# A change to a kernel

A Trainium2 kernel in raw Bass. Each change is traced through the code before it is run; then its result is given, and at the end why.

## The inputs

From the reference program:

~~~python
kernel_name = 'mk_conv_preact_d2_conv_nhwc128_r4_1607e8'
~~~

The reference program's inputs, by name, type and shape:

~~~text
x: float32 [1, 96, 96, 32]
L0_conv_mask: float32 [1, 96, 96]
L0_conv_ln_gamma: float32 [32]
L0_conv_ln_beta: float32 [32]
L0_conv_w_bias: float32 [4, 32]
L0_conv_wq: float32 [4, 32, 32]
L0_conv_wk: float32 [4, 32, 32]
L0_conv_wv: float32 [4, 32, 32]
L0_conv_wg: float32 [4, 32, 32]
L0_conv_bg: float32 [4, 32]
L0_conv_wo: float32 [32, 128]
L0_conv_bo: float32 [32]
L1_conv_mask: float32 [1, 96, 96]
L1_conv_ln_in_w: float32 [32]
L1_conv_ln_in_b: float32 [32]
L1_conv_a_g_w: float32 [32, 32]
L1_conv_a_g_b: float32 [32]
L1_conv_a_p_w: float32 [32, 32]
L1_conv_a_p_b: float32 [32]
L1_conv_b_g_w: float32 [32, 32]
L1_conv_b_g_b: float32 [32]
L1_conv_b_p_w: float32 [32, 32]
L1_conv_b_p_b: float32 [32]
L1_conv_g_w: float32 [32, 32]
L1_conv_g_b: float32 [32]
L1_conv_ln_out_w: float32 [32]
L1_conv_ln_out_b: float32 [32]
L1_conv_z_w: float32 [32, 32]
L1_conv_z_b: float32 [32]
~~~

## The kernel

This version passes the check below. Parts that the changes do not touch are left out, as marked.

~~~python
from contextlib import ExitStack
import concourse.bass as bass
from concourse import mybir
N = 96
C = 32
H = 4
HD = H * C
COPIES = 4
P = 128
TOKENS = N * N
GROUP = 4
BLOCKS = N // GROUP
GN = GROUP * N
CHUNKS = 4
CB = BLOCKS // CHUNKS
BODY = 8
SLOTS = 4
GATES = 3
VALUES = 2
PW = (GATES + VALUES) * C
BANK = 512
QUADS = BLOCKS // 4
FIRST_STACK = 4
STORES = 3
EPS = 1e-5
INF = 1e9
def triangle_kernel(nc, x, mask0, gamma0, beta0, w_bias, wq, wk, wv, wg, bg, wo, bo,
# ... lines 28 to 31 left out
    ALU = mybir.AluOpType
    ACT = mybir.ActivationFunctionType
    AX = mybir.AxisListType
    ctx = ExitStack()
    with ctx:
        def sb(name, shape, dt=f32):
            return ctx.enter_context(nc.sbuf_tensor(name, shape, dt))
        def sem(name):
            return ctx.enter_context(nc.semaphore(name))
        maps = sb("maps", [N, 3, BLOCKS, GROUP, C])
        xt = maps[:, 0]
        res = sb("res", [N, BLOCKS, GROUP, C])
# ... lines 44 to 46 left out
        x_stack = sb("x_stack", [P, GROUP, BLOCKS, N], f32r)
# ... lines 48 to 61 left out
        bg_half = sb("bg_half", [HD, 1])
# ... lines 63 to 73 left out
        wa_st = sb("wa_st", [P, HD], f32r)
        wv_st = sb("wv_st", [P, HD], f32r)
        wg_st = sb("wg_st", [P, HD], f32r)
# ... lines 77 to 79 left out
        wo_t = sb("wo_t", [HD, C])
        tri_g = sb("tri_g", [P, GROUP, GATES * C])
        tri_v = sb("tri_v", [P, GROUP, VALUES * C])
        tri_z = sb("tri_z", [P, GROUP, C])
        tri_b = sb("tri_b", [P, PW + C], f32r)
        rows_hi = sb("rows_hi", [2, PW + C], f32r)
        lo_row = sb("lo_row", [2, 1])
        ones_r = sb("ones_r", [P, N], f32r)
        part = sb("part", [N, 2, CHUNKS, C])
        total = sb("total", [N, 2, C])
        chan = sb("chan", [N, 6, C])
        tok = sb("tok", [N, 6, BLOCKS, GROUP])
        u_split = sb("u_split", [P, 2, GN], f32r)
        xs = sb("xs", [P, 2, GROUP, N], f32r)
        u_st = sb("u_st", [P, 2, H, GROUP, N], f32r)
        pair_bias = sb("pair_bias", [N, H, N])
        bias_hi = sb("bias_hi", [P, H, N], f32r)
        bias_lo = sb("bias_lo", [P, 2, GROUP, H, N], f32r)
        neg_max = sb("neg_max", [N, BODY, H])
        den = sb("den", [N, BODY, H])
        rden = sb("rden", [N, BODY, H])
        probs = sb("probs", [N, SLOTS, H, N])
        probs_t = sb("probs_t", [P, 2, H, N])
        v_sb = sb("v_sb", [P, 2, GROUP, HD])
        g_sb = sb("g_sb", [HD, 2, GROUP, N])
        o_sb = sb("o_sb", [HD, 2, GROUP, N])
        gates_ab = sb("gates_ab", [N, 2, GROUP, VALUES * C])
        masked = sb("masked", [N, 2, GROUP, VALUES * C])
        SHARED = max(3 * BLOCKS * N, 2 * C * N + BLOCKS * N)
        shared = sb("shared", [P, SHARED])
        x_t = shared[:, 0:BLOCKS * N].rearrange("p (b j) -> p b j", j=N)
        x_parts = shared[:, BLOCKS * N:3 * BLOCKS * N].rearrange("p (t b j) -> p t b j", t=2, j=N)
        ab = shared[0:N, 0:2 * C * N].rearrange("k (t h i) -> k t h i", t=2, h=C)
        zn_t = shared[:, 2 * C * N:2 * C * N + BLOCKS * N].rearrange("p (b j) -> p b j", j=N)
        tn_t = zn_t
        blocks_t = square.rearrange("j b f c -> j (b f c)").rearrange("j (b c f) -> j b c f", c=C, f=GROUP)
        tri_t = xt
        mask_flat = maps[0:2 * GROUP].rearrange("p t b f c -> p (t b f c)").rearrange(
            "p (b n) -> p b n", b=BLOCKS)
        bias_t = gate_sb[0:GROUP * H].rearrange("p b f c -> p (b f c)")[:, 0:BLOCKS * N].rearrange(
            "p (b j) -> p b j", j=N)
        banks = [ctx.enter_context(nc.psum_tensor(f"bank{n}", [P, BANK], f32)) for n in range(8)]
        bank_uv = banks[0]
        bank_gy = banks[1]
        bank_t = banks[2]
        bank_o = banks[3]
        bank_s = banks[4:8]
        x_loaded = [sem(f"x_loaded{f}") for f in range(GROUP)]
        weights_loaded = sem("weights_loaded")
        weights2_loaded = sem("weights2_loaded")
        ident_zeroed = sem("ident_zeroed")
        ident_made = sem("ident_made")
        zeroed = sem("zeroed")
# ... lines 133 to 145 left out
        biased = sem("biased")
# ... lines 147 to 164 left out
        u_done = sem("u_done")
        u_hi = sem("u_hi")
        u_lo = sem("u_lo")
        staged = [sem(f"staged{n}") for n in range(2)]
        v_done = sem("v_done")
        v_ready = sem("v_ready")
        g_done = sem("g_done")
        g_ready = sem("g_ready")
        scores_done = sem("scores_done")
# ... lines 174 to 178 left out
        t_ready = sem("t_ready")
        pv_done = sem("pv_done")
        o_ready = sem("o_ready")
        y_done = sem("y_done")
        y_added = sem("y_added")
# ... lines 184 to 194 left out
        def row(v):
            return v.rearrange("(o c) -> o c", o=1)
        def need(eng, s, value):
            if not isinstance(value, int) or value > 0:
                eng.wait_ge(s, value)
        tri_weights = [a_g_w, b_g_w, g_w, a_p_w]
        tri_biases = [a_g_b, b_g_b, g_b, a_p_b, b_p_b, z_b]
        norm_rows = [gamma0, beta0, ln_in_w, ln_in_b, ln_out_w, ln_out_b]
        S_AHEAD, T_BEHIND, PV_BEHIND = 2, 3, 4
        Y_AFTER = 2 * GROUP + 1
        STEPS = N - GROUP + Y_AFTER + 2
        def live(r, m):
            return 0 <= BODY * r + m < N if isinstance(r, int) else True
        def group(r, m):
            return r * (BODY // GROUP) + m // GROUP
        def par(m):
            return (m // GROUP) % 2
        def uses(r, m):
            return r + m // BODY + 1
        def run_steps(eng, step):
            for m in range(BODY):
                step(0, m)
            with eng.Fori(1, N // BODY - 2) as r:
                for m in range(BODY):
                    step(r, m)
            for s in range(N - 2 * BODY, STEPS):
                step(s // BODY, s % BODY)
        BIAS_AFTER = 3
        STAGED = 6
        ZEROED = 4
        WEIGHT_DMAS = 16 * (9 + len(norm_rows))
# ... lines 226 to 228 left out
        def _(sp):
            for f in range(GROUP):
                sp.dma_start(xt[:, :, f, :],
                             x[0, f * BLOCKS:(f + 1) * BLOCKS].rearrange("b j c -> j b c")).then_inc(x_loaded[f], 16)
            for n, v in enumerate(norm_rows):
                sp.dma_start(norm_in[n:n + 1, :], row(v)).then_inc(weights_loaded, 16)
            sp.dma_start(mask1_in[:, :], mask1[0]).then_inc(weights2_loaded, 16)
            sp.dma_start(tri_in2[:, :], b_p_w).then_inc(weights2_loaded, 16)
            sp.dma_start(wz_in[:, :], z_w).then_inc(weights2_loaded, 16)
            for n, w in enumerate(tri_weights):
                sp.dma_start(tri_in[n * C:(n + 1) * C, :], w).then_inc(weights2_loaded, 16)
            for n, v in enumerate(tri_biases):
                sp.dma_start(rows_in[:, n * C:(n + 1) * C], row(v).to_broadcast([2, C])).then_inc(weights2_loaded, 16)
            def stack(at, blocks, done):
                for k in range(COPIES):
                    sp.dma_start(x_stack[k * C:(k + 1) * C, :, bass.ds(at, blocks), :].bitcast(f32).rearrange("c f b j -> c f (b j)"),
                                 x_parts[:, k % 2, bass.ds(at, blocks), :].rearrange("p b j -> p (b j)")).then_inc(done, 16)
            sp.wait_ge(parts_ready, FIRST_STACK // 4)
            stack(0, FIRST_STACK, stacked)
            sp.wait_ge(mask_split, 2)
            sp.wait_ge(transposed, QUADS)
            sp.wait_ge(biased, CHUNKS)
            for t in range(2):
                sp.dma_start(mask_flat[t * GROUP:(t + 1) * GROUP],
                             mask_parts[:, t].rearrange("i h k -> i (h k)")).then_inc(mask_spread, 16)
            sp.wait_ge(bias_copied, QUADS)
            for h in range(H):
                sp.dma_start(pair_bias[:, h, :], bias_t[h * GROUP:(h + 1) * GROUP]).then_inc(bias_spread, 16)
            sp.wait_ge(zeroed, ZEROED)
            def stage(g, p):
                sp.dma_start(xs[:, p].bitcast(f32),
                             x_stack[:, :, bass.ds(g, 1), :].rearrange("p f b j -> p f (b j)").bitcast(f32)
                             ).then_inc(staged[p], 16)
                sp.dma_start(bias_lo[N:N + 2, p].bitcast(f32).rearrange("t f h k -> t f (h k)"),
                             mask_flat[:, bass.ds(g, 1), :]).then_inc(staged[p], 16)
                for t, split_done in enumerate((u_hi, u_lo)):
                    sp.wait_ge(split_done, g + 1)
                    for k in (2 * t, 2 * t + 1):
                        sp.dma_start(
                            u_st[k * C:(k + 1) * C, p].bitcast(f32).rearrange("c h f k -> c h (f k)"),
                            u_split[:, t].bitcast(f32)).then_inc(staged[p], 16)
            def step_sp(r, m):
                if m % GROUP or not live(r, m + GROUP):
                    return
                g = group(r, m) + 1
                need(sp, v_done, g - 1)
                stage(g, par(m + GROUP))
                if m == 0 and live(r, BODY + GROUP * (FIRST_STACK - 2)):
                    need(sp, stacked_more, 16 * COPIES * r)
                    stack(2 * r + FIRST_STACK, 2, stacked_more)
            sp.wait_ge(stacked, 16 * COPIES)
            sp.wait_ge(mask_spread, 32)
            stage(0, 0)
            sp.wait_ge(parts_ready, QUADS)
            run_steps(sp, step_sp)
            for n in range(STORES):
                at = slice(n * BLOCKS // STORES, (n + 1) * BLOCKS // STORES)
                sp.wait_ge(out_ready, (n + 1) * QUADS // STORES)
                for f in range(GROUP):
                    sp.dma_start(out[0, f * BLOCKS:(f + 1) * BLOCKS][at].rearrange("b j c -> j b c"),
                                 square[:, at, f, :]).then_inc(stored, 16)
            sp.wait_ge(stored, 16 * STORES * GROUP)
        @block.gpsimd
        def _(pool):
# ... lines 293 to 305 left out
            for n in range(CHUNKS):
                rows = slice(n * CB, (n + 1) * CB)
                pool.tensor_tensor(res[:, rows], xt[:, rows], bo_row[:, None, None, :].to_broadcast([N, CB, GROUP, C]),
                                   ALU.add).then_inc(biased, 1)
            def normalise(r, m):
                if not live(r, m):
                    return
                pool.wait_ge(rden_ready, BODY * r + m + 1)
                pool.tensor_tensor(probs[:, m % SLOTS], probs[:, m % SLOTS],
                                   rden[:, m, :].unsqueeze(2).to_broadcast([N, H, N]),
                                   ALU.mult).then_inc(probs_ready, 1)
            run_steps(pool, normalise)
        @block.scalar
        def _(act):
# ... lines 320 to 328 left out
            def squares(k):
                need(act, summed, CHUNKS * k)
                for n in range(CHUNKS):
                    act.wait_ge(centered, CHUNKS * k + n + 1)
                    act.activation(square[:, n * CB:(n + 1) * CB], work[:, n * CB:(n + 1) * CB],
                                   ACT.Square).then_inc(squared, 1)
            def roots(k, t):
                act.wait_ge(var_ready, k + 1)
                act.activation(t[:, 2], t[:, 1], ACT.Sqrt).then_inc(root_ready, 1)
            act.wait_ge(weights_loaded, WEIGHT_DMAS)
            act.activation(wq_in[:, :, :], wq_in[:, :, :], ACT.Copy, scale=float(C) ** -0.5).then_inc(wq_scaled, 1)
            for n in range(3):
                act.wait_ge(prep_mm, n + 1)
                need(act, prep_split, n)
                act.activation(w_hi[:, :], banks[n][:, 0:HD], ACT.Copy).then_inc(prep_hi, 1)
            act.activation(w_wide[0:H], wb_in[:, :].unsqueeze(2).to_broadcast([H, C, GROUP]), ACT.Copy)
            act.activation(norm_wide[:, :, :], norm_in[:, :].unsqueeze(2).to_broadcast([6, C, GROUP]),
                           ACT.Copy).then_inc(widened, 1)
            act.wait_ge(prep_mm, 4)
            act.wait_ge(consts_made, 3)
# ... lines 349 to 351 left out
            act.activation(bg_half[:, :], bg_col[:, :], ACT.Copy, scale=0.5)
            act.activation(wo_t[:, :], banks[4][:, 0:C], ACT.Copy, scale=0.5).then_inc(prep_copied, 1)
            squares(0)
            roots(0, chan)
            act.wait_ge(weights2_loaded, WEIGHT2_DMAS)
            for n, w in enumerate((tri_in[:, :], tri_in2[:, :], wz_in[:, :])):
# ... lines 358 to 360 left out
                act.activation(w_wide[0:rows], w.unsqueeze(2).to_broadcast([rows, C, GROUP]),
                               ACT.Copy).then_inc(widened, 1)
            act.wait_ge(prep2_mm, 4)
            for f in range(GROUP):
# ... lines 365 to 368 left out
                act.activation(tri_z[:, f, :], banks[5][:, 0:C], ACT.Copy, scale=of)
            act.activation(mask1_t[:, :], banks[2][0:N, 0:N], ACT.Copy).then_inc(prep2_copied, 1)
            squares(1)
            roots(1, tok)
            act.wait_ge(prep_copied, 1)
            for b in range(QUADS + BIAS_AFTER):
                if b < QUADS:
                    act.wait_ge(transposed, b + 1)
                    act.activation(x_t[:, 4 * b:4 * b + 4, :].rearrange("p b j -> p (b j)"), banks[b % 4][:, 0:GN],
                                   ACT.Identity, scale=gb[:, 0:1], bias=gb[:, 1:2]).then_inc(x_t_ready, 1)
                if b >= BIAS_AFTER:
                    q = b - BIAS_AFTER
                    act.wait_ge(bias_mm, q + 1)
                    act.activation(bias_t[:, 4 * q:4 * q + 4, :].rearrange("p b j -> p (b j)"),
                                   banks[4 + q % 4][0:GROUP * H, 0:GN], ACT.Copy).then_inc(bias_copied, 1)
            def high_part(g, before, times):
                act.wait_ge(u_done, g + 1)
                need(act, staged[before], 16 * STAGED * times)
                act.activation(u_split[:, 0], bank_uv[:, 0:GN], ACT.Copy).then_inc(u_hi, 1)
            def step_act(r, m):
                if not live(r, m):
                    return
                s = BODY * r + m
                act.wait_ge(max_ready, s + 1)
                need(act, t_done, s + 1 - SLOTS)
                for h in range(H):
                    e = act.activation(probs[:, m % SLOTS, h], bank_s[m % 4][0:N, h * N:(h + 1) * N],
                                       ACT.Exp, bias=neg_max[:, m, h:h + 1], accum_out=den[:, m, h:h + 1])
                e.then_inc(exp_done, 1)
                if m % GROUP == 0 and live(r, m + 2 * GROUP):
                    high_part(group(r, m) + 2, par(m + GROUP), uses(r, m + GROUP))
                if m % GROUP == 3:
                    g = group(r, m)
                    act.wait_ge(g_done, g + 1)
                    need(act, o_ready, g - 1)
                    act.activation(g_sb[:, par(m)].rearrange("p i q -> p (i q)"), bank_gy[:, 0:GN], ACT.Tanh,
                                   scale=0.5, bias=bg_half[:, 0:1]).then_inc(g_ready, 1)
            high_part(0, 0, 0)
            act.wait_ge(bias_ready, 1)
            for i in range(GROUP):
                act.activation(bias_lo[0:N, 1, i], bias_lo[0:N, 0, 0].bitcast(f32), ACT.Copy).then_inc(bias_copy, 1)
            high_part(1, 0, 1)
            run_steps(act, step_act)
            squares(2)
            roots(2, chan)
            squares(3)
            roots(3, tok)
            for b in range(BLOCKS):
                act.wait_ge(proj_done, 2 * b + 1)
                need(act, ab_ready, b - 1)
                gates = banks[b % 2][0:N, 0:GATES * HD].rearrange("p (f c) -> p f c", f=GROUP)
                act.activation(gates_ab[:, b % 2], gates[:, :, 0:2 * C], ACT.Sigmoid).then_inc(gates_ready, 1)
                act.activation(gate_sb[:, b], gates[:, :, 2 * C:3 * C], ACT.Sigmoid).then_inc(gates_ready, 1)
            for b in range(C // GROUP):
                act.wait_ge(tri_done, b + 1)
                act.activation(tri_t[:, :, :, b * GROUP:(b + 1) * GROUP].rearrange("p b f h -> p h f b"),
                               banks[4 + b % 4][0:N, 0:GN].rearrange("p (h f b) -> p h f b", h=GROUP, f=GROUP),
                               ACT.Copy).then_inc(tri_copied, 1)
            squares(4)
            roots(4, tok)
        @block.vector
        def _(dve):
            chain = [0]
            def link(ins):
                chain[0] += 1
                ins.then_inc(dve_chain, 1)
                dve.wait_ge(dve_chain, chain[0])
            def split(dst, hi, src, lows):
                return dve.scalar_tensor_tensor(dst, hi.bitcast(f32), lows, src, ALU.mult, ALU.add)
# ... lines 438 to 445 left out
            dve.tensor_reduce(members[:, :], ident[:, :].rearrange("p (c f) -> p f c", f=GROUP), AX.X,
                              ALU.add).then_inc(consts_made, 1)
            dve.tensor_scalar(lo_row[:, :], ident[0:2, 1:2], -1.0, None, ALU.mult)
            link(dve.memset(ident_r[N:P, :].bitcast(f32), 0.0))
            dve.memset(ident_r[N:N + 2, :].bitcast(f32), 1.0).then_inc(consts_made, 1)
            def root_of(t, q, k, scale):
                dve.tensor_scalar(t[:, 1], q, scale, EPS, ALU.mult, ALU.add).then_inc(var_ready, 1)
                dve.wait_ge(root_ready, k + 1)
                link(dve.reciprocal(t[:, 3], t[:, 2]))
            def chunk(n):
                return slice(n * CB, (n + 1) * CB)
            def weight_stacks():
                for n, dst in enumerate((wa_st, wv_st, wg_st)):
                    dve.wait_ge(prep_hi, n + 1)
                    to = dst[:, :] if n else dst[:, :].rearrange("p (c h) -> p h c", h=H)
                    at = (lambda v: v) if n else (lambda v: v.rearrange("p (h c) -> p h c", h=H))
                    split(to, at(w_hi[:, :]), at(banks[n][:, 0:HD]), lo_w[:, 0:1]).then_inc(prep_split, 1)
                link(dve.tensor_scalar(mask_v[:, :], mask_in[:, :], -1.0, INF, ALU.add, ALU.mult))
                over_heads = mask_v[:, None, :].to_broadcast([N, H, N])
                dve.tensor_copy(mask_parts[:, 0].bitcast(f32r), over_heads).then_inc(mask_split, 1)
                dve.wait_ge(mask_split, 1)
                dve.tensor_tensor(mask_parts[:, 1].bitcast(f32r), over_heads, mask_parts[:, 0],
                                  ALU.subtract).then_inc(mask_split, 1)
            def group_norm(src, layer):
# ... lines 470 to 478 left out
                dve.tensor_reduce(total[:, 0, :], part[:, 0].rearrange("p n c -> p c n"), AX.X,
                                  ALU.add).then_inc(chan_total, 1)
                if not layer:
                    weight_stacks()
# ... lines 483 to 487 left out
                for n in range(CHUNKS):
                    dve.wait_ge(squared, CHUNKS * k + n + 1)
                    dve.tensor_reduce(part[:, 1, n, :], square[:, chunk(n)].rearrange("p b f c -> p c (b f)"),
                                      AX.X, ALU.add).then_inc(summed, 1)
                dve.wait_ge(summed, CHUNKS * (k + 1))
                dve.tensor_reduce(total[:, 1, :], part[:, 1].rearrange("p n c -> p c n"), AX.X,
                                  ALU.add).then_inc(chan_total, 1)
                dve.wait_ge(chan_mm, k + 2)
                root_of(chan, bank_s[3][0:N, 0:C], k, 1.0 / TOKENS)
                for n in range(CHUNKS):
                    link(dve.tensor_tensor(work[:, chunk(n)], work[:, chunk(n)], over_rows(chan[:, 3, :]), ALU.mult))
            def over_rows(v):
                return v[:, None, None, :].to_broadcast([N, CB, GROUP, C])
            def over_channels(v):
                return v.unsqueeze(3).to_broadcast([N, CB, GROUP, C])
            def layer_norm(src, k):
# ... lines 504 to 508 left out
                for n in range(CHUNKS):
                    dve.wait_ge(squared, CHUNKS * k + n + 1)
                    dve.tensor_reduce(tok[:, 5, chunk(n)], square[:, chunk(n)], AX.X, ALU.add).then_inc(summed, 1)
                dve.wait_ge(summed, CHUNKS * (k + 1))
                root_of(tok, tok[:, 5], k, 1.0 / C)
                for n in range(CHUNKS):
# ... lines 515 to 518 left out
            for b in range(QUADS):
                at = slice(4 * b, 4 * b + 4)
                dve.wait_ge(x_t_ready, b + 1)
                link(dve.tensor_copy(x_parts[:, 0, at, :].bitcast(f32r), x_t[:, at, :]))
                dve.tensor_tensor(x_parts[:, 1, at, :].bitcast(f32r), x_t[:, at, :], x_parts[:, 0, at, :],
                                  ALU.subtract).then_inc(parts_ready, 1)
            dve.wait_ge(weights2_loaded, WEIGHT2_DMAS)
            link(dve.tensor_copy(rows_hi[:, :], rows_in[:, :]))
            split(tri_b[0:2, :], rows_hi[:, :], rows_in[:, :], lo_row[:, 0:1]).then_inc(rows_split, 1)
            def low_part(g):
                dve.wait_ge(u_hi, g + 1)
                dve.tensor_tensor(u_split[:, 1], bank_uv[:, 0:GN], u_split[:, 0].bitcast(f32),
                                  ALU.subtract).then_inc(u_lo, 1)
            low_part(0)
            dve.wait_ge(bias_spread, 16 * H)
            dve.wait_ge(zeroed, ZEROED)
            link(dve.tensor_copy(bias_hi[0:N], pair_bias[:, :, :]))
            for i in range(GROUP):
                dve.tensor_tensor(bias_lo[0:N, 0, i], pair_bias[:, :, :], bias_hi[0:N].bitcast(f32),
                                  ALU.subtract).then_inc(bias_ready, 1)
            def minus_max(r, m):
                dve.wait_ge(scores_done, BODY * r + m + 1)
                dve.tensor_reduce(neg_max[:, m % BODY, :],
                                  bank_s[m % 4][0:N, 0:H * N].rearrange("p (h k) -> p h k", h=H),
                                  AX.X, ALU.max, negate=True).then_inc(max_ready, 1)
            def step_dve(r, m):
                s = BODY * r + m
                n = m % GROUP
                if n == 0 and live(r, m - 2 * GROUP):
                    g, p = group(r, m - 2 * GROUP), par(m)
                    dve.wait_ge(pv_done, GROUP * g + GROUP)
                    dve.wait_ge(g_ready, g + 1)
                    dve.scalar_tensor_tensor(o_sb[:, p].rearrange("p i q -> p (i q)"),
                                             g_sb[:, p].rearrange("p i q -> p (i q)"), 1.0, bank_o[:, 0:GN],
                                             ALU.add, ALU.mult).then_inc(o_ready, 1)
                if live(r, m + 1):
                    minus_max(r, m + 1)
                if n == 1 and live(r, m + 2 * GROUP):
                    low_part(group(r, m) + 2)
                if n == 3 and live(r, m):
                    g = group(r, m)
                    dve.wait_ge(v_done, g + 1)
                    need(dve, pv_done, GROUP * g - GROUP)
                    dve.tensor_copy(v_sb[0:N, par(m)].rearrange("p i c -> p (i c)"),
                                    bank_uv[0:N, :]).then_inc(v_ready, 1)
                if live(r, m - T_BEHIND):
                    dve.wait_ge(t_done, s - T_BEHIND + 1)
                    need(dve, pv_done, s - T_BEHIND - 1)
                    dve.tensor_copy(probs_t[0:N, (m - T_BEHIND) % 2].rearrange("p h q -> p (h q)"),
                                    bank_t[0:N, 0:H * N]).then_inc(t_ready, 1)
                if live(r, m - 1):
                    dve.wait_ge(exp_done, s)
                    at = (m - 1) % BODY
                    dve.reciprocal(rden[:, at, :], den[:, at, :]).then_inc(rden_ready, 1)
                if n == 2 and live(r, m - 1 - Y_AFTER):
                    g = group(r, m - 1 - Y_AFTER)
                    dve.wait_ge(y_done, g + 1)
                    dve.wait_ge(biased, CHUNKS)
                    rows = res[:, bass.ds(g, 1)].rearrange("p b f c -> p (b f c)")
                    dve.tensor_tensor(rows, bank_gy[0:N, GN:BANK], rows, ALU.add).then_inc(y_added, 1)
            low_part(1)
            minus_max(0, 0)
            run_steps(dve, step_dve)
            dve.wait_ge(y_added, BLOCKS)
            group_norm(res, 1)
            layer_norm(work, 3)
            for b in range(QUADS):
                dve.wait_ge(block_t, b + 1)
                dve.tensor_scalar(zn_t[:, 4 * b:4 * b + 4, :].rearrange("p b j -> p (b j)"), banks[b % 4][:, 0:GN],
                                  gb[:, 2:3], gb[:, 3:4], ALU.mult, ALU.add).then_inc(zn_ready, 1)
            dve.wait_ge(prep2_copied, 1)
            for b in range(BLOCKS):
# ... lines 591 to 596 left out
                dve.tensor_tensor(
                    ab.rearrange("k t h (f b) -> k f (t h) b", f=GROUP)[:, :, :, b],
                    banks[2 + b % 2][0:N, 0:VALUES * HD].rearrange("p (f c) -> p f c", f=GROUP),
                    masked[:, b % 2], ALU.mult).then_inc(ab_ready, 1)
            dve.wait_ge(tri_copied, C // GROUP)
            layer_norm(tri_t, 4)
            for b in range(QUADS):
                dve.wait_ge(block_t, QUADS + b + 1)
                dve.tensor_scalar(tn_t[:, 4 * b:4 * b + 4, :].rearrange("p b j -> p (b j)"), banks[b % 4][:, 0:GN],
                                  gb[:, 4:5], gb[:, 5:6], ALU.mult, ALU.add).then_inc(tn_ready, 1)
            for b in range(QUADS):
                at = slice(4 * b, 4 * b + 4)
                dve.wait_ge(z_done, b + 1)
                link(dve.tensor_tensor(square[:, at], banks[4 + b % 4][0:N, :].rearrange("p (b f c) -> p b f c", f=GROUP, c=C),
                                       gate_sb[:, at], ALU.mult))
                dve.tensor_tensor(square[:, at], square[:, at], res[:, at], ALU.add).then_inc(out_ready, 1)
        @block.tensor
        def _(pe):
            pe.wait_ge(ident_made, 1)
            def fourfold(bank, at, w, moving):
                for k in range(COPIES):
                    mm = pe.matmul(bank[k * C:(k + 1) * C, at], w, moving, start=True, stop=True)
                return mm
            def wide(w):
                return w.rearrange("p c f -> p (c f)")
            def channel_sums(layer, t):
                pe.wait_ge(chan_total, 2 * layer + t + 1)
                pe.matmul(bank_s[t + 2][0:N, 0:C], ones[:, :], total[:, t, :], start=True, stop=True).then_inc(chan_mm, 1)
            pe.wait_ge(consts_made, 3)
            channel_sums(0, 0)
            pe.wait_ge(weights_loaded, WEIGHT_DMAS)
            pe.wait_ge(wq_scaled, 1)
            for h in range(H):
                mm = fourfold(banks[0], slice(h * C, (h + 1) * C), wk_in[:, h, :], wq_in[:, h, :])
            mm.then_inc(prep_mm, 1)
            fourfold(banks[1], slice(0, HD), wv_in[:, :], ident[:, :]).then_inc(prep_mm, 1)
            fourfold(banks[2], slice(0, HD), wg_in[:, :], ident[:, :]).then_inc(prep_mm, 1)
            pe.wait_ge(widened, 1)
            pe.transpose(banks[3][:, 0:H], wide(w_wide[0:H]), ident[0:H, 0:H])
# ... lines 636 to 638 left out
            def block_transposes(b, done, after, ready):
                pe.wait_ge(normed, CHUNKS * done + (4 * b + 3) // CB + 1)
                need(pe, ready, b - 3)
                for n in range(4):
                    mm = pe.transpose(banks[b % 4][:, n * N:(n + 1) * N],
                                      blocks_t[:, 4 * b + n].rearrange("p c f -> p (c f)"), ident[0:N, 0:N])
                mm.then_inc(after, 1)
            pe.wait_ge(weights2_loaded, WEIGHT2_DMAS)
            pe.wait_ge(prep_split, 3)
            pe.wait_ge(prep_copied, 1)
            for n, (bank, rows) in enumerate(((banks[3], HD), (banks[4], C), (banks[5], C))):
                pe.wait_ge(widened, n + 2)
                pe.transpose(bank[:, 0:rows], wide(w_wide[0:rows]), ident[0:rows, 0:rows]).then_inc(prep2_mm, 1)
            pe.transpose(banks[2][0:N, 0:N], mask1_in[:, :], ident[0:N, 0:N]).then_inc(prep2_mm, 1)
            pe.wait_ge(prep2_copied, 1)
            for b in range(QUADS + BIAS_AFTER - 1):
                if b < QUADS:
                    block_transposes(b, 0, transposed, x_t_ready)
                q = b - BIAS_AFTER + 1
                if q >= 0:
                    pe.wait_ge(x_t_ready, q + 1)
                    need(pe, bias_copied, q - 3)
                    pe.matmul(banks[4 + q % 4][0:GROUP * H, 0:GN], wb_diag[:, :, :].rearrange("p h f -> p (h f)"),
                              x_t[:, 4 * q:4 * q + 4, :].rearrange("p b j -> p (b j)"),
                              start=True, stop=True).then_inc(bias_mm, 1)
            def u_projection(g):
                need(pe, u_lo, g)
                need(pe, v_ready, g - 2)
                pe.matmul(bank_uv[:, 0:GN], wa_st[:, :], x_stack[:, :, bass.ds(g, 1), :].rearrange("p f b j -> p f (b j)"),
                          start=True, stop=True).then_inc(u_done, 1)
            def scores_of(r, m):
                g, p, i = group(r, m), par(m), m % GROUP
                if i == 0:
                    pe.wait_ge(staged[p], 16 * STAGED * uses(r, m))
                need(pe, exp_done, BODY * r + m - 3)
                scores = bank_s[m % 4][0:N, 0:H * N]
                pe.matmul(scores, xs[:, p, i, :], u_st[:, p, :, i, :], start=True, stop=False)
                pe.matmul(scores, ident_r[:, :], bias_hi[:, :, :].rearrange("p h k -> p (h k)"),
                          start=False, stop=False)
                pe.matmul(scores, ident_r[:, :], bias_lo[:, p, i].rearrange("p h k -> p (h k)"),
                          start=False, stop=True).then_inc(scores_done, 1)
            def step_pe(r, m):
                s = BODY * r + m
                n = m % GROUP
                if live(r, m + S_AHEAD):
                    scores_of(r, m + S_AHEAD)
                if n == 0 and live(r, m + 2 * GROUP):
                    need(pe, stacked_more, 16 * COPIES * r)
                    u_projection(group(r, m) + 2)
                if live(r, m - T_BEHIND):
                    pe.wait_ge(probs_ready, s - T_BEHIND + 1)
                    need(pe, t_ready, s - T_BEHIND)
                    for h in range(H):
                        mm = pe.transpose(bank_t[0:N, h * N:(h + 1) * N], probs[:, (m - T_BEHIND) % SLOTS, h, :],
                                          ident[0:N, 0:N])
                    mm.then_inc(t_done, 1)
                if n == 1 and live(r, m - Y_AFTER):
                    g, p = group(r, m - Y_AFTER), par(m - Y_AFTER)
                    pe.wait_ge(o_ready, g + 1)
                    pe.wait_ge(g_ready, min(g + 2, BLOCKS) if isinstance(r, int) else g + 2)
                    for i in range(GROUP):
                        mm = pe.matmul(bank_gy[0:N, GN + i * C:GN + (i + 1) * C], o_sb[:, p, i, :], wo_t[:, :],
                                       start=True, stop=True)
                    mm.then_inc(y_done, 1)
                if live(r, m) and n == 2:
                    g, p = group(r, m), par(m)
                    need(pe, g_ready, g)
                    if live(r, m - 1 - Y_AFTER):
                        pe.wait_ge(y_added, group(r, m - 1 - Y_AFTER) + 1)
                    pe.matmul(bank_gy[:, 0:GN], wg_st[:, :], xs[:, p].rearrange("p i q -> p (i q)"),
                              start=True, stop=True).then_inc(g_done, 1)
                    pe.wait_ge(u_lo, min(g + 3, BLOCKS) if isinstance(r, int) else g + 3)
                    for i in range(GROUP):
                        mm = pe.matmul(bank_uv[0:N, i * HD:(i + 1) * HD], xs[:, p, i, :], wv_st[:, :],
                                       start=True, stop=True)
                    mm.then_inc(v_done, 1)
                if live(r, m - PV_BEHIND):
                    j = m - PV_BEHIND
                    g, p, i = group(r, j), par(j), j % GROUP
                    pe.wait_ge(t_ready, s - PV_BEHIND + 1)
                    if i == 0:
                        pe.wait_ge(v_ready, g + 1)
                        need(pe, o_ready, g)
                    for h in range(H):
                        mm = pe.matmul(bank_o[h * C:(h + 1) * C, i * N:(i + 1) * N],
                                       v_sb[:, p, i, h * C:(h + 1) * C], probs_t[:, j % 2, h, :],
                                       start=True, stop=True)
                    mm.then_inc(pv_done, 1)
            pe.wait_ge(stacked, 16 * COPIES)
            u_projection(0)
# ... lines 729 to 741 left out
            for b in range(BLOCKS):
                need(pe, gates_ready, 2 * b - 2)
                need(pe, ab_ready, b - 1)
                for bank, w, at, width in ((banks[b % 2], tri_g, 0, GATES * C),
# ... lines 746 to 749 left out
                    pe.matmul(to, zn_t[:, b, :], w[:, :, :].rearrange("p f c -> p (f c)"),
                              start=False, stop=True).then_inc(proj_done, 1)
            pe.wait_ge(ab_ready, BLOCKS)
            for b in range(C // GROUP):
                need(pe, tri_copied, b - 3)
                for n in range(GROUP):
                    h = b * GROUP + n
                    mm = pe.matmul(banks[4 + b % 4][0:N, n * N:(n + 1) * N], ab[:, 1, h, :], ab[:, 0, h, :],
                                   start=True, stop=True)
                mm.then_inc(tri_done, 1)
            for b in range(QUADS):
                block_transposes(b, 2, block_t, tn_ready)
# ... lines 762 to 771 left out
_INS = ["x", "L0_conv_mask", "L0_conv_ln_gamma", "L0_conv_ln_beta", "L0_conv_w_bias", "L0_conv_wq",
# ... lines 773 to 776 left out
def kernel(**inputs):
# ... lines 778 to 783 left out
    for name in _INS:
        a = _np.ascontiguousarray(inputs[name])
        arrays[f"in_{name}"] = a
        args.append(nc.dram_tensor(f"in_{name}", a.shape, _mybir.dt.from_np(a.dtype), kind="ExternalInput").ap())
    args.append(nc.dram_tensor("out_y", inputs["x"].shape, _mybir.dt.float32, kind="ExternalOutput").ap())
# ... lines 789 to 792 left out
~~~

## The check

Each version is built for the chip and then run in the instruction-level simulator with its race detector on. The run must end, and the outputs must be finite and agree with the reference within bounds. A version can fail by a data race, a semaphore race, a deadlock, NaN or inf, wrong values, a read of memory that it has not written, or a refusal by the build. The simulator fills memory that was never written with NaN and refuses most reads of bytes that still belong to an earlier tile.

## Change 1, to the kernel above

~~~diff
--- before.py
+++ after.py
@@ -89,7 +89,7 @@
         total = sb("total", [N, 2, C])
         chan = sb("chan", [N, 6, C])
         tok = sb("tok", [N, 6, BLOCKS, GROUP])
-        u_split = sb("u_split", [P, 2, GN], f32r)
+        u_split = sb("u_split", [P, 2, 2, GN], f32r)
         xs = sb("xs", [P, 2, GROUP, N], f32r)
         u_st = sb("u_st", [P, 2, H, GROUP, N], f32r)
         pair_bias = sb("pair_bias", [N, H, N])
@@ -103,8 +103,6 @@
         v_sb = sb("v_sb", [P, 2, GROUP, HD])
         g_sb = sb("g_sb", [HD, 2, GROUP, N])
         o_sb = sb("o_sb", [HD, 2, GROUP, N])
-        gates_ab = sb("gates_ab", [N, 2, GROUP, VALUES * C])
-        masked = sb("masked", [N, 2, GROUP, VALUES * C])
         SHARED = max(3 * BLOCKS * N, 2 * C * N + BLOCKS * N)
         shared = sb("shared", [P, SHARED])
         x_t = shared[:, 0:BLOCKS * N].rearrange("p (b j) -> p b j", j=N)
@@ -116,11 +114,13 @@
         tri_t = xt
         mask_flat = maps[0:2 * GROUP].rearrange("p t b f c -> p (t b f c)").rearrange(
             "p (b n) -> p b n", b=BLOCKS)
+        gates_ab, masked = (probs[:, 2 * t:2 * t + 2].rearrange("j s h k -> j s (h k)")[:, :, 0:GROUP * VALUES * C]
+                            .rearrange("j s (f c) -> j s f c", f=GROUP) for t in range(2))
         bias_t = gate_sb[0:GROUP * H].rearrange("p b f c -> p (b f c)")[:, 0:BLOCKS * N].rearrange(
             "p (b j) -> p b j", j=N)
         banks = [ctx.enter_context(nc.psum_tensor(f"bank{n}", [P, BANK], f32)) for n in range(8)]
-        bank_uv = banks[0]
-        bank_gy = banks[1]
+        bank_ug = banks[0]
+        bank_v = banks[1]
         bank_t = banks[2]
         bank_o = banks[3]
         bank_s = banks[4:8]
@@ -201,8 +201,8 @@
         tri_biases = [a_g_b, b_g_b, g_b, a_p_b, b_p_b, z_b]
         norm_rows = [gamma0, beta0, ln_in_w, ln_in_b, ln_out_w, ln_out_b]
         S_AHEAD, T_BEHIND, PV_BEHIND = 2, 3, 4
-        Y_AFTER = 2 * GROUP + 1
-        STEPS = N - GROUP + Y_AFTER + 2
+        Y_AFTER = 2 * GROUP + 3
+        STEPS = N - GROUP + Y_AFTER + 1
         def live(r, m):
             return 0 <= BODY * r + m < N if isinstance(r, int) else True
         def group(r, m):
@@ -266,12 +266,12 @@
                     for k in (2 * t, 2 * t + 1):
                         sp.dma_start(
                             u_st[k * C:(k + 1) * C, p].bitcast(f32).rearrange("c h f k -> c h (f k)"),
-                            u_split[:, t].bitcast(f32)).then_inc(staged[p], 16)
+                            u_split[:, p, t].bitcast(f32)).then_inc(staged[p], 16)
             def step_sp(r, m):
                 if m % GROUP or not live(r, m + GROUP):
                     return
                 g = group(r, m) + 1
-                need(sp, v_done, g - 1)
+                need(sp, scores_done, GROUP * (g - 1))
                 stage(g, par(m + GROUP))
                 if m == 0 and live(r, BODY + GROUP * (FIRST_STACK - 2)):
                     need(sp, stacked_more, 16 * COPIES * r)
@@ -381,12 +381,13 @@
                     act.wait_ge(bias_mm, q + 1)
                     act.activation(bias_t[:, 4 * q:4 * q + 4, :].rearrange("p b j -> p (b j)"),
                                    banks[4 + q % 4][0:GROUP * H, 0:GN], ACT.Copy).then_inc(bias_copied, 1)
-            def high_part(g, before, times):
+            def high_part(g, p):
                 act.wait_ge(u_done, g + 1)
-                need(act, staged[before], 16 * STAGED * times)
-                act.activation(u_split[:, 0], bank_uv[:, 0:GN], ACT.Copy).then_inc(u_hi, 1)
+                act.activation(u_split[:, p, 0], bank_ug[:, 0:GN], ACT.Copy).then_inc(u_hi, 1)
             def step_act(r, m):
                 if not live(r, m):
+                    if m % GROUP == 0 and live(r, m - GROUP):
+                        gate_of(group(r, m - GROUP), par(m - GROUP))
                     return
                 s = BODY * r + m
                 act.wait_ge(max_ready, s + 1)
@@ -395,19 +396,19 @@
                     e = act.activation(probs[:, m % SLOTS, h], bank_s[m % 4][0:N, h * N:(h + 1) * N],
                                        ACT.Exp, bias=neg_max[:, m, h:h + 1], accum_out=den[:, m, h:h + 1])
                 e.then_inc(exp_done, 1)
-                if m % GROUP == 0 and live(r, m + 2 * GROUP):
-                    high_part(group(r, m) + 2, par(m + GROUP), uses(r, m + GROUP))
-                if m % GROUP == 3:
-                    g = group(r, m)
-                    act.wait_ge(g_done, g + 1)
-                    need(act, o_ready, g - 1)
-                    act.activation(g_sb[:, par(m)].rearrange("p i q -> p (i q)"), bank_gy[:, 0:GN], ACT.Tanh,
-                                   scale=0.5, bias=bg_half[:, 0:1]).then_inc(g_ready, 1)
-            high_part(0, 0, 0)
+                if m % GROUP == 1 and live(r, m + 2 * GROUP):
+                    high_part(group(r, m) + 2, par(m))
+                if m % GROUP == 0 and live(r, m - GROUP):
+                    gate_of(group(r, m - GROUP), par(m - GROUP))
+            def gate_of(g, p):
+                act.wait_ge(g_done, g + 1)
+                act.activation(g_sb[:, p].rearrange("p i q -> p (i q)"), bank_ug[:, 0:GN], ACT.Tanh,
+                               scale=0.5, bias=bg_half[:, 0:1]).then_inc(g_ready, 1)
+            high_part(0, 0)
             act.wait_ge(bias_ready, 1)
             for i in range(GROUP):
                 act.activation(bias_lo[0:N, 1, i], bias_lo[0:N, 0, 0].bitcast(f32), ACT.Copy).then_inc(bias_copy, 1)
-            high_part(1, 0, 1)
+            high_part(1, 1)
             run_steps(act, step_act)
             squares(2)
             roots(2, chan)
@@ -525,11 +526,11 @@
             dve.wait_ge(weights2_loaded, WEIGHT2_DMAS)
             link(dve.tensor_copy(rows_hi[:, :], rows_in[:, :]))
             split(tri_b[0:2, :], rows_hi[:, :], rows_in[:, :], lo_row[:, 0:1]).then_inc(rows_split, 1)
-            def low_part(g):
+            def low_part(g, p):
                 dve.wait_ge(u_hi, g + 1)
-                dve.tensor_tensor(u_split[:, 1], bank_uv[:, 0:GN], u_split[:, 0].bitcast(f32),
+                dve.tensor_tensor(u_split[:, p, 1], bank_ug[:, 0:GN], u_split[:, p, 0].bitcast(f32),
                                   ALU.subtract).then_inc(u_lo, 1)
-            low_part(0)
+            low_part(0, 0)
             dve.wait_ge(bias_spread, 16 * H)
             dve.wait_ge(zeroed, ZEROED)
             link(dve.tensor_copy(bias_hi[0:N], pair_bias[:, :, :]))
@@ -553,30 +554,30 @@
                                              ALU.add, ALU.mult).then_inc(o_ready, 1)
                 if live(r, m + 1):
                     minus_max(r, m + 1)
-                if n == 1 and live(r, m + 2 * GROUP):
-                    low_part(group(r, m) + 2)
-                if n == 3 and live(r, m):
+                if n == 2 and live(r, m + 2 * GROUP):
+                    low_part(group(r, m) + 2, par(m))
+                if n == 1 and live(r, m):
                     g = group(r, m)
                     dve.wait_ge(v_done, g + 1)
                     need(dve, pv_done, GROUP * g - GROUP)
                     dve.tensor_copy(v_sb[0:N, par(m)].rearrange("p i c -> p (i c)"),
-                                    bank_uv[0:N, :]).then_inc(v_ready, 1)
+                                    bank_v[0:N, :]).then_inc(v_ready, 1)
                 if live(r, m - T_BEHIND):
                     dve.wait_ge(t_done, s - T_BEHIND + 1)
                     need(dve, pv_done, s - T_BEHIND - 1)
                     dve.tensor_copy(probs_t[0:N, (m - T_BEHIND) % 2].rearrange("p h q -> p (h q)"),
                                     bank_t[0:N, 0:H * N]).then_inc(t_ready, 1)
+                if n == 3 and live(r, m - Y_AFTER):
+                    g = group(r, m - Y_AFTER)
+                    dve.wait_ge(y_done, g + 1)
+                    dve.wait_ge(biased, CHUNKS)
+                    rows = res[:, bass.ds(g, 1)].rearrange("p b f c -> p (b f c)")
+                    dve.tensor_tensor(rows, bank_t[0:N, GN:BANK], rows, ALU.add).then_inc(y_added, 1)
                 if live(r, m - 1):
                     dve.wait_ge(exp_done, s)
                     at = (m - 1) % BODY
                     dve.reciprocal(rden[:, at, :], den[:, at, :]).then_inc(rden_ready, 1)
-                if n == 2 and live(r, m - 1 - Y_AFTER):
-                    g = group(r, m - 1 - Y_AFTER)
-                    dve.wait_ge(y_done, g + 1)
-                    dve.wait_ge(biased, CHUNKS)
-                    rows = res[:, bass.ds(g, 1)].rearrange("p b f c -> p (b f c)")
-                    dve.tensor_tensor(rows, bank_gy[0:N, GN:BANK], rows, ALU.add).then_inc(y_added, 1)
-            low_part(1)
+            low_part(1, 1)
             minus_max(0, 0)
             run_steps(dve, step_dve)
             dve.wait_ge(y_added, BLOCKS)
@@ -661,11 +662,12 @@
                     pe.matmul(banks[4 + q % 4][0:GROUP * H, 0:GN], wb_diag[:, :, :].rearrange("p h f -> p (h f)"),
                               x_t[:, 4 * q:4 * q + 4, :].rearrange("p b j -> p (b j)"),
                               start=True, stop=True).then_inc(bias_mm, 1)
+            def x_block(g):
+                return x_stack[:, :, bass.ds(g, 1), :].rearrange("p f b j -> p f (b j)")
             def u_projection(g):
                 need(pe, u_lo, g)
-                need(pe, v_ready, g - 2)
-                pe.matmul(bank_uv[:, 0:GN], wa_st[:, :], x_stack[:, :, bass.ds(g, 1), :].rearrange("p f b j -> p f (b j)"),
-                          start=True, stop=True).then_inc(u_done, 1)
+                need(pe, g_ready, g - 2)
+                pe.matmul(bank_ug[:, 0:GN], wa_st[:, :], x_block(g), start=True, stop=True).then_inc(u_done, 1)
             def scores_of(r, m):
                 g, p, i = group(r, m), par(m), m % GROUP
                 if i == 0:
@@ -682,36 +684,38 @@
                 n = m % GROUP
                 if live(r, m + S_AHEAD):
                     scores_of(r, m + S_AHEAD)
-                if n == 0 and live(r, m + 2 * GROUP):
+                if n == 0 and live(r, m):
+                    g, p = group(r, m), par(m)
+                    need(pe, v_ready, g)
+                    for i in range(GROUP):
+                        mm = pe.matmul(bank_v[0:N, i * HD:(i + 1) * HD], xs[:, p, i, :], wv_st[:, :],
+                                       start=True, stop=True)
+                    mm.then_inc(v_done, 1)
+                if n == 1 and live(r, m + 2 * GROUP):
                     need(pe, stacked_more, 16 * COPIES * r)
                     u_projection(group(r, m) + 2)
+                if n == 3 and live(r, m):
+                    g = group(r, m)
+                    need(pe, g_ready, g)
+                    pe.wait_ge(u_lo, min(g + 3, BLOCKS) if isinstance(r, int) else g + 3)
+                    pe.matmul(bank_ug[:, 0:GN], wg_st[:, :], x_block(g), start=True, stop=True).then_inc(g_done, 1)
+                if n == 3 and live(r, m - Y_AFTER):
+                    g, p = group(r, m - Y_AFTER), par(m - Y_AFTER)
+                    pe.wait_ge(o_ready, g + 1)
+                    need(pe, t_ready, min(s - T_BEHIND, N) if isinstance(r, int) else s - T_BEHIND)
+                    for i in range(GROUP):
+                        mm = pe.matmul(bank_t[0:N, GN + i * C:GN + (i + 1) * C], o_sb[:, p, i, :], wo_t[:, :],
+                                       start=True, stop=True)
+                    mm.then_inc(y_done, 1)
                 if live(r, m - T_BEHIND):
                     pe.wait_ge(probs_ready, s - T_BEHIND + 1)
                     need(pe, t_ready, s - T_BEHIND)
+                    if n == 0 and live(r, m - 1 - Y_AFTER):
+                        pe.wait_ge(y_added, group(r, m - 1 - Y_AFTER) + 1)
                     for h in range(H):
                         mm = pe.transpose(bank_t[0:N, h * N:(h + 1) * N], probs[:, (m - T_BEHIND) % SLOTS, h, :],
                                           ident[0:N, 0:N])
                     mm.then_inc(t_done, 1)
-                if n == 1 and live(r, m - Y_AFTER):
-                    g, p = group(r, m - Y_AFTER), par(m - Y_AFTER)
-                    pe.wait_ge(o_ready, g + 1)
-                    pe.wait_ge(g_ready, min(g + 2, BLOCKS) if isinstance(r, int) else g + 2)
-                    for i in range(GROUP):
-                        mm = pe.matmul(bank_gy[0:N, GN + i * C:GN + (i + 1) * C], o_sb[:, p, i, :], wo_t[:, :],
-                                       start=True, stop=True)
-                    mm.then_inc(y_done, 1)
-                if live(r, m) and n == 2:
-                    g, p = group(r, m), par(m)
-                    need(pe, g_ready, g)
-                    if live(r, m - 1 - Y_AFTER):
-                        pe.wait_ge(y_added, group(r, m - 1 - Y_AFTER) + 1)
-                    pe.matmul(bank_gy[:, 0:GN], wg_st[:, :], xs[:, p].rearrange("p i q -> p (i q)"),
-                              start=True, stop=True).then_inc(g_done, 1)
-                    pe.wait_ge(u_lo, min(g + 3, BLOCKS) if isinstance(r, int) else g + 3)
-                    for i in range(GROUP):
-                        mm = pe.matmul(bank_uv[0:N, i * HD:(i + 1) * HD], xs[:, p, i, :], wv_st[:, :],
-                                       start=True, stop=True)
-                    mm.then_inc(v_done, 1)
                 if live(r, m - PV_BEHIND):
                     j = m - PV_BEHIND
                     g, p, i = group(r, j), par(j), j % GROUP
~~~

### Trace

1. Hunks in order.
- `u_split` grows to `[P, 2, 2, GN]` (parity p, part t).
- `gates_ab` and `masked` lose their own SBUF and become views of `probs`.
- Banks 0/1 become `bank_ug` (u and gate) and `bank_v`. y moves to `bank_t[0:N, GN:BANK]`.
- `Y_AFTER` goes 9 to 11, and `STEPS` = 96-4+11+1 = 104.
- SP: `stage` reads `u_split[:, p, t]` and waits `scores_done` instead of `v_done`.
- ACT: `high_part` drops its `staged` wait and moves to n==1. `gate_of` moves to n==0 of the next group and drops `o_ready`.
- DVE: `low_part` at n==2, v copy at n==1, y add at n==3.
- PE: v at n==0, u at n==1, gate at n==3 from `x_block(g)`, y at n==3 before the transposes, with a `y_added` wait at n==0.

2. Space and views. `u_split` adds 2·384·4 = 3072 B per partition; the removed tensors free 2·2·256·4 = 4096 B. The net is smaller. `probs[:, 2t:2t+2]` becomes [96,2,384], cut to 256 and split (4,64): the old shape. Do any `probs` uses overlap the new writes? The last readers are the PE transposes of item 95. ACT writes `gates_ab` only after `proj_done`, which PE increments later in its order. DVE has waited `t_done` 96 before that phase. The lines that write `masked` are left out; its shape and name are kept.

3. `u_split` without the `staged` wait. Can ACT overwrite part p while DMAs of group g still read it? `high_part(g+2, par(m))` follows exp of s=4g+1, which waited `act.wait_ge(max_ready, s + 1)`. DVE produced that after `scores_done` 4g+2, and PE issued scores 4g after `pe.wait_ge(staged[p], 16 * STAGED * uses(r, m))`. At g=0: 96 increments on `staged[0]` precede scores(0), so `high_part(2,0)` at step 1 is ordered. `low_part` follows through `u_hi`. Parity: g+2 and g agree. Closed.

4. `stage(g,p)` with `scores_done` at 4(g-1). It rewrites `xs[p]`, `u_st[p]` and the `bias_lo` rows last used by group g-2. Scores of items through 4g-5 are complete. Is the v matmul of g-2, which also reads `xs[p]`, complete? PE issues it at step 4g-8; scores(4g-5) is issued at step 4g-7, two ahead. The Trainium skill's TensorE page says matmuls start and complete in program order, so that score's increment covers v. The gate no longer reads `xs`, but `x_stack`, of which `xs` was a copy, so its values match. Block g was already read by `u_projection(g)`, so it is written.

5. `bank_ug`. PE order for group g: u(g+2) at step 4g+1 waits `u_lo` g+2 and `g_ready` g, so the preceding u and gate(g-1) were read. Gate(g) at 4g+3 waits `u_lo` g+3, so u(g+2) was read by ACT and then DVE. First trip: u(2) waits `u_lo` 2, gate(0) waits `u_lo` 3. Last: gate(22) and gate(23) wait min(25,24)=24 and 24, plus `g_ready` 22 and 23. ACT's gate read waits `g_done`. No two engines meet in the bank.

6. `bank_v`. PE v(g) waits `v_ready` g; DVE waits `v_done` g+1. Was bank 1 free at step 0? Its last shown earlier use is transpose b=5 (5%4=1), read by ACT; PE waits `x_t_ready` 6 for the bias matmul q=5. `v_sb` reuse waits `pv_done` 4g-4, all of group g-2, issued by PE step 4g-1, before the DVE copy of step 4g+1. Closed.

7. `g_sb` without `o_ready`. `gate_of(g)` writes the slot of g-2, read by DVE's o(g-2) at step 4g. ACT runs `gate_of(g)` after exp of 4g+4, whose `max_ready` 4g+5 comes from DVE step 4g+3. The Trainium skill's PSUM page calls the VectorE queue strict FIFO, and the o instruction precedes that reduction. The last trip, s=96, takes the not-live branch: group(12,-4)=23, par(-4)=1. ACT's previous step waited `max_ready` 96 from DVE step 94, after o(21) at 92. At s=100, `live` is false for 96, so there is no extra gate.

8. `bank_t`: transposes in columns 0:384, y in 384:512. At s=11, y(0) waits `o_ready` 1 and `t_ready` 8, so all older transposes are copied out. PE then transposes item 8. DVE's copy waits `t_done` 9, after both writes, and only then adds y. At s=12 PE waits `t_ready` 9 and `y_added` 1. Thus no PE write meets a DVE read. Every matmul opens with start=True and closes itself, so cleared bits harm nothing.
At symbolic r=1, m=0, the wait is group(1,-12)+1 = 0: harmless. A middle trip, s=80, waits `y_added` 18; y(17) ran at 79.

9. The tail. The `y_added` wait sits inside `if live(r, m - T_BEHIND)`; at s=100 item 97 is not live, so it is skipped. Can y(23) at s=103 overwrite y(22) while DVE reads it? y(23) waits `o_ready` 24. DVE issues y_add(22) at 99 and o(23) at 100 on the same FIFO. The bank page's strict FIFO orders the read before o(23), whose increment releases PE. At s=99, `t_ready` is min(96,96)=96. Step 103 is included in range(80,104). Closed by `pe.wait_ge(o_ready, g + 1)`.

10. `o_sb` reuse: o(g) at DVE step 4g+8 follows y_add(g-2) at 4g+3, which waited `y_done`. `res` is still covered by `biased`.

11. Does a cycle appear? u(g) at PE step 4g-7 needs gate_of(g-3), ACT step 4g-8, fed by PE gate at 4g-9, which needs low_part(g-1) at DVE 4g-10. Then high_part(g) is at ACT 4g-7, low_part(g) at DVE 4g-6, and scores(4g) at PE 4g-2 consumes the stage. DVE v copy at 4g+1 needs PE step 4g. y at PE s needs the DVE copy of step s-1; y add at DVE s needs PE s; PE s+1 needs that add. DVE's minus_max(s+1) precedes it and needs scores issued at PE s-1. Each of these waits goes backwards in step, or to a producer earlier within the same step. `stack` for blocks 4 and 5 is issued at SP r=0, before u(4) at PE step 9 needs it.

12. Left-out lines around `u_projection(0)` keep that call's signature, and the printed `high_part` and `low_part` calls all pass p. No fault stands. The riskiest new access is the last y write into `bank_t`, closed by `o_ready` 24. The forecast is a pass.

Verdict before the run: it passes the check (chance of passing: 91 in 100).

### Result

The version passed the check.

## Why change 1 passed

A near version failed with a data race:

~~~text
PsumBankConflict: PSUM bank conflict (core 0): PE WRITE(bank0) and the earlier Activation READ(bank0) both use PSUM bank 0, partitions 0-31, and nothing orders them: the earlier instruction is Activation instruction #487 and engine PE is only synchronized with Activation instructions through #482.
Prior Instruction I-731 : ACT Activation wait:S[g_done]>=23 out=[dt.float32@g_sb_set:[[768, 128], [1, 384]]] in=[dt.float32@bank0_set:[[512, 128], [1, 384]], dt.float32@bg_half_set:[[1, 128], [1, 1]], 0.5, 0] func=ActivationFunctionType.Tanh  update:S[g_ready]++1
[cut]
~~~

From that version to this one:

~~~diff
--- before.py
+++ after.py
@@ -697,4 +697,5 @@
                 if n == 3 and live(r, m):
                     g = group(r, m)
+                    need(pe, g_ready, g)
                     pe.wait_ge(u_lo, min(g + 3, BLOCKS) if isinstance(r, int) else g + 3)
                     pe.matmul(bank_ug[:, 0:GN], wg_st[:, :], x_block(g), start=True, stop=True).then_inc(g_done, 1)
~~~

Banks now pair u with the gate in `bank_ug`, so a gate matmul must not overwrite a gate that ACT has not finished reading. `need(pe, g_ready, g)` before it keeps that.

For most groups another wait would also do. `u_projection(g+2)`, issued earlier by PE, already waits `g_ready` g. Groups 22 and 23 have no such projection. For group 22, at step 91, `scores_of` item 93 waits `exp_done` 90, and ACT runs exp 89 after the Tanh of group 21. For group 23, at step 95, no scores remain. The last waited on `exp_done` 92, so it covers exp 91, while ACT runs the Tanh of group 22 after exp 92. The `u_lo` wait is 24 for both of these groups and orders nothing new.

The near version lacks that one line. Its message shows a Tanh with `wait:S[g_done]>=23`, which is group 22, reading bank 0. PE is synchronized only through #482, five instructions before #487: four exps and the Tanh. The PE writer is not named; gate matmul 23 is likely.

The rule comes from the message and the Trainium skill's PSUM page: two engines on one bank and quadrant must be ordered. The earlier kernel had the same wait before its `bank_gy` gate matmul.

On a chip. No chip run of this version is shown, and a pass in the simulator leaves that open.

The trace in hindsight. The forecast was right. Step 5 decided it: it gave gate(22) and gate(23) the wait `u_lo` 24 and "plus `g_ready` 22 and 23", and the second wait is what the near version lacks. It did not say that only the last group depends on it. Step 12 ranked the last y write as riskiest; the `o_ready` 24 order it cites also holds. Steps 2, 6 and 12 rested partly on left-out lines: the `masked` writes, bank 1's unseen uses and the `u_projection(0)` region. The pass settles those doubts for the simulator only.

To carry over. When two matmul results are made to share a PSUM bank, trace the reader-to-writer wait in the last groups, where the other producer and its waits have stopped and a clamped count such as `min(g + 3, BLOCKS)` no longer advances.
